# A change to a kernel

A Trainium2 kernel in Tile for eight cores. Each change is traced through the code before it is run; then its result is given, and at the end why.

## The inputs

From the reference program:

~~~python
kernel_name = 'mk_adj_resnorm_d1_adj_r2_9a4d7a'
_drawn_inputs = setup_float32
def setup_float32(seed: int=0):
    np.random.seed(seed)
    _w = jnp.asarray
    def _rec_inputs():
        import jax
        import jax.numpy as jnp
        _gk = jax.random.key(0)
        x = -0.0005207 + 1.001 * jax.random.normal(jax.random.fold_in(_gk, 1), (8, 1024, 64), jnp.float32)
        _a = jax.random.bernoulli(jax.random.fold_in(_gk, 2), 0.0078125, (1024, 1024))
        _a = jnp.logical_or(_a, jnp.swapaxes(_a, -1, -2))
        _a = jnp.logical_or(_a, jnp.eye(1024, dtype=bool))
        _af = _a.astype(jnp.float32)
        _af = _af * jax.random.uniform(jax.random.fold_in(_gk, 3), (1024, 1024), jnp.float32, 0.05, 1)
        adj = _af
        return (x, adj)
    x, adj = _rec_inputs()
    def _L0_gnn_setup():
        import jax, jax.numpy as jnp
        import numpy as np
        B, N, C_IN, C_OUT = (16, 1024, 64, 64)
        key = jax.random.key(0)
        ks = jax.random.split(key, 7)
        scale = 1.0 / np.sqrt(C_IN)
        return {'x': jax.random.normal(ks[0], (B, N, C_IN), dtype=jnp.float32), 'adj': jax.random.uniform(ks[1], (N, N), dtype=jnp.float32), 'Wq': jax.random.normal(ks[2], (C_OUT, C_IN), dtype=jnp.float32) * scale, 'bq': jax.random.normal(ks[3], (C_OUT,), dtype=jnp.float32) * scale, 'Wk': jax.random.normal(ks[4], (C_OUT, C_IN), dtype=jnp.float32) * scale, 'bk': jax.random.normal(ks[5], (C_OUT,), dtype=jnp.float32) * scale, 'Wv': jax.random.normal(ks[6], (C_OUT, C_IN), dtype=jnp.float32) * scale}
    _L0_gnn_all = _L0_gnn_setup()
    _L0_gnn_in = {k: v for k, v in _L0_gnn_all.items() if k in ('Wq', 'bq', 'Wk', 'bk', 'Wv')}
    del _L0_gnn_all
    return {'x': x, 'adj': adj, 'L0_gnn_Wq': _L0_gnn_in['Wq'], 'L0_gnn_bq': _L0_gnn_in['bq'], 'L0_gnn_Wk': _L0_gnn_in['Wk'], 'L0_gnn_bk': _L0_gnn_in['bk'], 'L0_gnn_Wv': _L0_gnn_in['Wv']}
def setup_float32(seed=0):
    import zlib
    import numpy as np
    out = dict(_drawn_inputs(seed))
    spreads = {}
    factors = {}
    for name, (base, spread) in spreads.items():
        noise = np.random.default_rng([zlib.crc32(name.encode()), seed]).standard_normal(out[name].shape)
        drawn = base * np.exp(spread * noise) if base else spread * noise
        out[name] = jnp.asarray(drawn.astype(out[name].dtype))
    for name, factor in factors.items():
        out[name] = (out[name] * factor).astype(out[name].dtype)
    return out
def setup_inputs():
    return {k: jnp.asarray(v).astype(jnp.bfloat16) for k, v in setup_float32(0).items()}
~~~

## The kernel

This version passes the check below.

~~~python
from concourse import bass, mybir
from concourse.replica_groups import get_dma_mask_from_physical, logical_to_physical_core_id
from concourse.libnrt import PhysicalAddress
BF = mybir.dt.bfloat16
F32 = mybir.dt.float32
ALU = mybir.AluOpType
ACT = mybir.ActivationFunctionType
AX = mybir.AxisListType
ENG = mybir.EngineType
def input_shard_spec():
    return {}
def route_to_rank0(arm):
    dst = logical_to_physical_core_id(arm.logical - arm.logical % 8)
    return PhysicalAddress.from_phys(dst), get_dma_mask_from_physical(arm.pa.phys, dst)
def batch_of(rank):
    return rank & 1 | (rank & 2) << 1 | (rank & 4) >> 1
def kernel(tc, ins, outs):
    nc = tc.nc
    LIMIT = 1e30
    VECTOR_SUMS = (0, 1, 4)
    out = outs[0]
    x, adj = ins["x"], ins["adj"]
    wq_d, wk_d, wv_d, bk_d = (ins["L0_gnn_" + n] for n in ("Wq", "Wk", "Wv", "bk"))
    groups = [list(range(8))]
    with (
        tc.sbuf_pool(name="sb", bufs=1) as sb,
        tc.psum_pool(name="ps_s", bufs=3) as ps_s,
        tc.psum_pool(name="ps_m", bufs=2) as ps_m,
    ):
        xb = sb.tile([128, 8, 64], BF, name="xb")
        adjr = sb.tile([128, 1024], BF, name="adjr")
        X = sb.tile([128, 8, 8, 64], BF, name="X")
        w = sb.tile([128, 3, 64], BF, name="w")
        bk = sb.tile([128, 1], BF, name="bk")
        nc.scalar.dma_start(out=w[0:64, 1], in_=wq_d[:, :])
        adj_v = adj.rearrange("(p r) k -> r p k", r=8)
        for arm in tc.SwitchCoreId([ENG.SP], n=128):
            rank = arm.logical % 8
            nc.sync.dma_start(out=xb[:], in_=x[batch_of(rank)].rearrange("(p t) c -> p t c", t=8))
            nc.sync.dma_start(out=w[0:64, 0], in_=wk_d[:, :])
            nc.sync.dma_start(out=bk[0:64], in_=bk_d[:].unsqueeze(1))
            nc.sync.dma_start(out=adjr[:], in_=adj_v[rank])
        for i in (0, 2, 1, 3):
            b = batch_of(2 * i)
            nc.sync.dma_start(out=X[:, 2 * i:2 * i + 2], in_=x.rearrange("b (p t) c -> p b t c", t=8)[:, b:b + 2])
        ident = sb.tile([128, 128], BF, name="ident")
        nc.gpsimd.memset(ident[:], 0.0)
        nc.gpsimd.affine_select(out=ident[:], in_=ident[:], compare_op=ALU.not_equal, fill=1.0,
                                base=0, pattern=[[-1, 128]], channel_multiplier=1)
        cen = sb.tile([64, 64], BF, name="cen")
        nc.gpsimd.memset(cen[:], -1.0 / 64)
        nc.gpsimd.affine_select(out=cen[:], in_=cen[:], compare_op=ALU.not_equal, fill=63.0 / 64,
                                base=0, pattern=[[-1, 64]], channel_multiplier=1)
        cen2 = sb.tile([128, 128], BF, name="cen2")
        nc.gpsimd.memset(cen2[:], 0.0)
        nc.gpsimd.memset(cen2[0:64, 0:64], -1.0 / 64)
        nc.gpsimd.memset(cen2[64:128, 64:128], -1.0 / 64)
        nc.gpsimd.affine_select(out=cen2[:], in_=cen2[:], compare_op=ALU.not_equal, fill=63.0 / 64,
                                base=0, pattern=[[-1, 128]], channel_multiplier=1)
        sq = [sb.tile([128, 4, 65], F32, name=f"sq{h}") for h in range(2)]
        for h in range(2):
            nc.gpsimd.memset(sq[h][:, :, 64], 1e-5)
        nc.gpsimd.dma_start(out=w[0:64, 2], in_=wv_d[:, :])
        wvc = sb.tile([128, 128], BF, name="wvc")
        nc.gpsimd.memset(wvc[:], 0.0)
        warm = sb.tile([128, 512], BF, name="warm")
        ones = sb.tile([128, 128], BF, name="ones")
        nc.gpsimd.memset(ones[:], 1.0)
        M = sb.tile([128, 128], BF, name="M")
        gb = sb.tile([128, 1], F32, name="gb")
        xT = sb.tile([128, 512], BF, name="xT")
        gT = sb.tile([128, 1024], BF, name="gT")
        aT = sb.tile([128, 8, 128], BF, name="aT")
        tsend = sb.tile([128, 8, 64], BF, name="tsend")
        tT = sb.tile([128, 2, 128], BF, name="tT")
        td = sb.tile([128, 4, 64], BF, name="td")
        flat = [sb.tile([128, 256], F32, name=f"flat{h}") for h in range(2)]
        eps = sb.tile([128, 1], F32, name="eps")
        nc.gpsimd.memset(eps[:], 1e-5)
        tlast = sb.tile([128, 64], F32, name="tlast")
        trecv = sb.tile([128, 8, 64], BF, name="trecv")
        P = sb.tile([128, 8, 1024], BF, name="P")
        nmax = sb.tile([128, 8], F32, name="nmax")
        rsum = sb.tile([128, 8], F32, name="rsum")
        rinv = sb.tile([128, 8], F32, name="rinv")
        ts = sb.tile([128, 8, 64], BF, name="ts")
        copy = sb.tile([128, 1024], BF, name="copy")
        junk = sb.tile([128, 1024], BF, name="junk")
        S = {}
        def scores(r):
            if r not in S:
                S[r] = ps_s.tile([128, 1024], F32, tag="S", name="S")
            at = 128 * (0, 1, 4, 5, 2, 3, 6, 7)[r]
            for h in range(2):
                rows = slice(64 * h, 64 * h + 64)
                nc.tensor.matmul(S[r][:, 512 * h:512 * h + 512], lhsT=gT[rows, at:at + 128], rhs=xT[rows, :],
                                 start=True, stop=True)
        def rowmax(r):
            nc.vector.tensor_reduce(nmax[:, r:r + 1], S[r][:, 0:128], axis=AX.X, op=ALU.max, negate=True)
        def exps(r):
            nc.scalar.activation(P[:, r], S[r][:], ACT.Exp, bias=nmax[:, r:r + 1],
                                 accum_out=None if r in VECTOR_SUMS else rsum[:, r:r + 1])
        def rowsum(r):
            nc.vector.tensor_scalar(out=junk[:], in0=P[:, r], scalar1=1.0, scalar2=0.0, op0=ALU.mult, op1=ALU.add,
                                    accum_out=rsum[:, r:r + 1])
        def scale(eng, r):
            eng.tensor_scalar(out=ts[:, r], in0=trecv[:, r], scalar1=rinv[:, r:r + 1], scalar2=None, op0=ALU.mult)
        def norm(eng, r0, r1):
            nc.vector.reciprocal(rinv[:, r0:r1], rsum[:, r0:r1])
            for r in range(r0, r1):
                scale(eng, r)
        def pv(r, last=3, lhs=ts, rhs=None):
            for h in range(2):
                nc.tensor.matmul(U[64 * h:64 * h + 64, :], lhsT=lhs[:, r], rhs=(P[:, r] if rhs is None else rhs)[:, 512 * h:512 * h + 512],
                                 start=r == 0, stop=r == last)
        with tc.manual_schedule(engines={ENG.PE, ENG.Activation, ENG.DVE}):
            nc.scalar.preload_act_table_set("natural_log_exp_and_others")
            nc.vector.memset(warm[:], 0.0)
            pz = ps_m.tile([128, 512], F32, tag="m", name="pz")
            def fill(dst, n, cols=512):
                for _ in range(n):
                    nc.tensor.matmul(dst[:, 0:cols], lhsT=warm[:, 0:128], rhs=warm[:, 0:cols], start=True, stop=True)
            fill(pz[:], 4)
            fill(pz[:], 1, 256)
            px = [ps_s.tile([128, 2, 512], BF, tag="S", name=f"px{i}") for i in range(2)]
            def transpose_x(i):
                for t in range(4):
                    half = slice(64 * (t // 2), 64 * (t // 2) + 64)
                    nc.tensor.transpose(px[i][half, 0, 128 * (t % 2):128 * (t % 2) + 128], xb[:, 4 * i + t], ident[:])
                nc.vector.tensor_copy(out=xT[:, 256 * i:256 * i + 256], in_=px[i][:, 0, 0:256])
            transpose_x(0)
            pm = ps_s.tile([128, 2, 512], F32, tag="S", name="pm")
            for h in range(2):
                half = slice(64 * h, 64 * h + 64)
                nc.tensor.matmul(pm[half, 0, 0:64], lhsT=w[0:64, 0], rhs=w[0:64, 1], start=True, stop=True)
            nc.scalar.copy(M[:].rearrange("p (a b) -> p a b", a=2), pm[:, 0, 0:64].unsqueeze(1).broadcast_to([128, 2, 64]))
            transpose_x(1)
            for h in range(2):
                half = slice(64 * h, 64 * h + 64)
                nc.tensor.matmul(pm[half, 1, 0:1], lhsT=w[0:64, 1], rhs=bk[0:64], start=True, stop=True)
            nc.scalar.copy(gb[:], pm[:, 1, 0:1])
            pg0 = ps_m.tile([128, 512], F32, tag="m", name="pg0")
            nc.tensor.matmul(pg0[:, 0:128], lhsT=M[0:64, :], rhs=xT[0:64, 0:128], start=True, stop=True)
            nc.vector.tensor_scalar(out=gT[:, 0:128], in0=pg0[:, 0:128], scalar1=gb[:], scalar2=None, op0=ALU.add)
            pg = [ps_s.tile([128, 512], F32, tag="S", name=f"pg{i + 1}") for i in range(2)]
            nc.tensor.matmul(pg[0][:, 0:384], lhsT=M[0:64, :], rhs=xT[0:64, 128:512], start=True, stop=True)
            nc.tensor.matmul(pg[1][:], lhsT=M[64:128, :], rhs=xT[64:128, :], start=True, stop=True)
            nc.vector.tensor_scalar(out=gT[:, 128:512], in0=pg[0][:, 0:384], scalar1=gb[:], scalar2=None, op0=ALU.add)
            nc.scalar.activation(gT[:, 512:1024], pg[1][:], ACT.Identity, bias=gb[:])
            nc.tensor.matmul(pg0[:, 128:256], lhsT=gT[0:64, 0:128], rhs=xT[0:64, 0:128], start=True, stop=True)
            nc.vector.tensor_reduce(nmax[:, 0:1], pg0[:, 128:256], axis=AX.X, op=ALU.max, negate=True)
            scores(0)
            ad = adjr[:].rearrange("p (q t) -> p t q", t=8)
            pa = []
            def transpose_adj(i):
                pa.append(ps_m.tile([128, 4, 128], BF, tag="m", name=f"pa{i}"))
                for t in range(4):
                    nc.tensor.transpose(pa[i][:, t], ad[:, 4 * i + t], ident[:])
            exps(0)
            scores(1)
            rowmax(1)
            scores(2)
            exps(1)
            transpose_adj(0)
            rowmax(2)
            rowsum(0)
            nc.vector.tensor_copy(out=aT[:, 0:4], in_=pa[0][:])
            transpose_adj(1)
            nc.vector.tensor_copy(out=aT[:, 4:8], in_=pa[1][:])
            pt = [ps_m.tile([128, 512], F32, tag="m", name=f"pt{i}") for i in range(2)]
            part = [slice(0, 6), slice(6, 8)]
            def tmat(i):
                for t in range(8):
                    nc.tensor.matmul(pt[i][:, 0:64 * (part[i].stop - part[i].start)], lhsT=aT[:, t], rhs=X[:, part[i], t, :],
                                     start=t == 0, stop=t == 7)
            def evacuate_t(i):
                nc.vector.tensor_copy(out=tsend[:, part[i]].rearrange("p r f -> p (r f)"),
                                      in_=pt[i][:, 0:64 * (part[i].stop - part[i].start)])
            scores(3)
            rowmax(3)
            exps(2)
            scores(4)
            rowsum(1)
            rowmax(4)
            exps(3)
            tmat(0)
            nc.vector.reciprocal(rinv[:, 0:1], rsum[:, 0:1])
            nc.vector.tensor_scalar(out=copy[:], in0=P[:, 0], scalar1=rinv[:, 0:1], scalar2=None, op0=ALU.mult)
            evacuate_t(0)
            scores(5)
            rowmax(5)
            tmat(1)
            evacuate_t(1)
            with tc.collective(replica_groups=groups, shared_outs=[trecv[:]], sems=1) as cc:
                inc = cc.remote_dma_broadcast_einops(trecv[:], tsend[:], remote_sem=cc.sems[0],
                                                     rearrange="R P S F -> S P R F")
                cc.wait_inc(cc.sems[0], inc, acquire=[trecv[:]])
            pw = ps_m.tile([128, 512], F32, tag="m", name="pw")
            for h in range(2):
                half = slice(64 * h, 64 * h + 64)
                nc.tensor.matmul(pw[half, 0:64], lhsT=w[0:64, 2], rhs=cen[:], start=True, stop=True)
            tt = ps_m.tile([128, 1024], BF, tag="m", name="tt")
            U = ps_m.tile([128, 512], F32, tag="m", name="U")
            tp = ps_m.tile([128, 4, 64], F32, tag="m", name="tp")
            halves = [slice(0, 64), slice(64, 128)]
            def residual(h):
                for c in range(2):
                    at = 128 * (2 * h + c)
                    for half in halves:
                        nc.tensor.matmul(po[h][half, c], lhsT=xT[:, at + half.start:at + half.stop], rhs=cen2[:],
                                         start=c == 0, stop=False, skip_group_check=True)
            for half in halves:
                nc.vector.tensor_copy(out=wvc[half, half], in_=pw[half, 0:64])
            scores(6)
            rowmax(6)
            exps(4)
            nc.vector.reciprocal(rinv[:, 1:4], rsum[:, 1:4])
            exps(5)
            scores(7)
            rowmax(7)
            exps(6)
            rowsum(4)
            po = [ps_s.tile([128, 2, 2, 64], F32, tag="S", name=f"po{h}") for h in range(2)]
            residual(0)
            for j in range(2):
                for i in range(2):
                    nc.tensor.transpose(tt[halves[i], 128 * j:128 * j + 128], trecv[:, 4 + 2 * j + i], ident[:])
            scale(nc.vector, 1)
            scale(nc.gpsimd, 2)
            scale(nc.vector, 3)
            nc.vector.tensor_copy(out=tT[:].rearrange("p j m -> p (j m)"), in_=tt[:, 0:256])
            pv(0, lhs=trecv, rhs=copy)
            pv(1)
            for j in range(2):
                for half in halves:
                    nc.tensor.matmul(tp[half, 2 * j:2 * j + 2].rearrange("p r f -> p (r f)"), lhsT=tT[:, j, half], rhs=wvc[:], start=True, stop=True)
            pv(2)
            pv(3)
            residual(1)
            exps(7)
            def direct(r, h):
                for c in range(2):
                    for l in range(2):
                        n = 512 * l + 128 * (2 * h + c)
                        nc.tensor.matmul(po[h][:, c, l], lhsT=P[:, r, n:n + 128], rhs=td[:, r - 4], start=False, stop=False, skip_group_check=True)
            def project(h):
                for c in range(2):
                    nc.tensor.matmul(po[h][:, c].rearrange("p l f -> p (l f)"), lhsT=uT[h][:, 128 * c:128 * c + 128], rhs=wvc[:],
                                     start=False, stop=False, skip_group_check=True)
            uT = [sb.tile([128, 256], BF, name=f"uT{h}") for h in range(2)]
            nc.vector.reciprocal(rinv[:, 4:7], rsum[:, 4:7])
            nc.vector.tensor_copy(out=tlast[:], in_=tp[:, 3])
            nc.vector.tensor_tensor(out=td[:, 0:3], in0=tp[:, 0:3], in1=rinv[:, 4:7].unsqueeze(2).broadcast_to([128, 3, 64]), op=ALU.mult)
            for r in range(4, 7):
                direct(r, 0)
            for h in range(2):
                nc.scalar.copy(uT[h][:], U[:, 256 * h:256 * h + 256])
            project(0)
            fine = sb.tile([128, 8], BF, name="fine")
            count = sb.tile([1, 1], mybir.dt.int32, name="count")
            safe = ps_s.tile([128, 1024], F32, tag="S", name="safe")
            nc.vector.reciprocal(rinv[:, 7:8], rsum[:, 7:8])
            nc.vector.tensor_scalar(out=fine[:], in0=rsum[:], scalar1=LIMIT, scalar2=None, op0=ALU.is_le)
            nc.vector.tensor_scalar(out=td[:, 3], in0=tlast[:], scalar1=rinv[:, 7:8], scalar2=None, op0=ALU.mult)
            direct(7, 0)
            nc.tensor.matmul(safe[:, 0:8], lhsT=ones[:], rhs=fine[:], start=True, stop=True)
            nc.vector.tensor_reduce(count[:], safe[0:1, 0:8], axis=AX.X, op=ALU.min)
            for r in range(4, 7):
                direct(r, 1)
            project(1)
            direct(7, 1)
            every = sb.tile([128, 2, 8, 256], BF, name="every")
            yo = [sb.tile([128, 256], BF, name=f"yo{h}") for h in range(2)]
            var = [sb.tile([128, 4], F32, name=f"var{h}") for h in range(2)]
            lnv = [sb.tile([128, 4], F32, name=f"lnv{h}") for h in range(2)]
            rstd = [sb.tile([128, 4], F32, name=f"rstd{h}") for h in range(2)]
            ov = out.rearrange("b (p h t) c -> h p b (t c)", h=2, t=4)
            with tc.collective(replica_groups=groups, shared_outs=[every[:]], sems=4) as cc:
                def squares(h):
                    return po[h][:].rearrange("p c l f -> p (c l) f")
                def square(h):
                    nc.scalar.activation(sq[h][:, :, 0:64], po[h][:].rearrange("p c l f -> p (c l) f"), ACT.Square, scale=0.125)
                    nc.vector.tensor_reduce(var[h][:], sq[h][:], axis=AX.X, op=ALU.add)
                def square_vector(h):
                    nc.scalar.activation(sq[h][:, 2:4, 0:64], po[h][:, 1], ACT.Square, scale=0.125)
                def square_scalar(h):
                    for l in range(2):
                        nc.scalar.activation(sq[h][:, l, 0:64], po[h][:, 0, l], ACT.Square, scale=0.125, accum_out=var[h][:, l:l + 1])
                    nc.scalar.activation(lnv[h][:, 0:2], var[h][:, 0:2], ACT.Ln, bias=eps[:])
                def reduce(h):
                    nc.vector.tensor_reduce(var[h][:, 2:4], sq[h][:, 2:4], axis=AX.X, op=ALU.add)
                    nc.scalar.activation(lnv[h][:, 2:4], var[h][:, 2:4], ACT.Ln)
                def rsqrt(h):
                    nc.scalar.activation(rstd[h][:], lnv[h][:], ACT.Exp, scale=-0.5)
                def output(eng, h, z):
                    eng.tensor_tensor(out=yo[h][:].rearrange("p (l c f) -> p c l f", l=2, c=2), in0=z,
                                      in1=rstd[h][:].rearrange("p (c l) -> p c l", c=2).unsqueeze(3).broadcast_to([128, 2, 2, 64]), op=ALU.mult)
                square_vector(0)
                square_scalar(0)
                reduce(0)
                square_vector(1)
                rsqrt(0)
                output(nc.vector, 0, po[0][:])
                square_scalar(1)
                reduce(1)
                rsqrt(1)
                output(nc.vector, 1, po[1][:])
                ok = nc.values_load(count[:], engines=[ENG.PE, ENG.Activation, ENG.Pool, ENG.DVE])
                with tc.If(ok < 128):
                    for r in range(8):
                        S[r] = safe
                        scores(r)
                        nc.vector.tensor_reduce(nmax[:, r:r + 1], safe[:], axis=AX.X, op=ALU.max, negate=True)
                        exps(r)
                        if r in VECTOR_SUMS:
                            rowsum(r)
                        norm(nc.vector, r, r + 1)
                        pv(r, last=7)
                    for h in range(2):
                        nc.scalar.copy(uT[h][:], U[:, 256 * h:256 * h + 256])
                        residual(h)
                        project(h)
                        square(h)
                        nc.scalar.activation(lnv[h][:], var[h][:], ACT.Ln)
                        rsqrt(h)
                        nc.vector.tensor_copy(out=flat[h][:], in_=po[h][:].rearrange("p c l f -> p (c l f)"))
                        output(nc.gpsimd, h, flat[h][:].rearrange("p (c l f) -> p c l f", c=2, l=2))
                for arm in tc.SwitchCoreId([ENG.Pool, ENG.SP], n=128):
                    rank = arm.logical % 8
                    if not rank:
                        cc.wait_entry_barrier(synchronizes=[every[:]])
                    if rank:
                        pa0, mask = route_to_rank0(arm)
                        b = batch_of(rank)
                        for h in range(2):
                            cc.remote_dma(every[:, h, b], yo[h][:], remote_sem=cc.sems[b // 4 * 2 + h],
                                          pid=pa0.pnc, routing_id=pa0.rid, dma_engine_mask=mask)
                    else:
                        n_inc = [0, 0]
                        for s in range(1, 8):
                            a = logical_to_physical_core_id(arm.logical + s)
                            n_inc[batch_of(s) // 4] += get_dma_mask_from_physical(a, arm.pa.phys).bit_count()
                        for h in range(2):
                            (nc.gpsimd if h else nc.sync).dma_start(out=ov[h][:, 0], in_=yo[h][:])
                            for k in range(2):
                                slots = slice(4 * k + (k == 0), 4 * k + 4)
                                cc.wait_inc(cc.sems[2 * k + h], n_inc[k], acquire=[every[:, h, slots]])
                                nc.sync.dma_start(out=ov[h][:, slots], in_=every[:, h, slots])
~~~

## The check

Each version is built for the chip and then run in the instruction-level simulator with its race detector on. The run must end, and the outputs must be finite and agree with the reference within bounds. A version can fail by a data race, a semaphore race, a deadlock, NaN or inf, wrong values, a read of memory that it has not written, or a refusal by the build. The simulator fills memory that was never written with NaN and refuses most reads of bytes that still belong to an earlier tile. Tile gives a tile its slot at its first write; tiles of one tag take their slots in the order in which the code first writes them, while other ready work may be reordered; a deadlock over slots is found when the kernel is built.

## Change 1, to the kernel above

~~~diff
--- before.py
+++ after.py
@@ -57,9 +57,7 @@
         nc.gpsimd.memset(cen2[64:128, 64:128], -1.0 / 64)
         nc.gpsimd.affine_select(out=cen2[:], in_=cen2[:], compare_op=ALU.not_equal, fill=63.0 / 64,
                                 base=0, pattern=[[-1, 128]], channel_multiplier=1)
-        sq = [sb.tile([128, 4, 65], F32, name=f"sq{h}") for h in range(2)]
-        for h in range(2):
-            nc.gpsimd.memset(sq[h][:, :, 64], 1e-5)
+        sq = [sb.tile([128, 4, 64], F32, name=f"sq{h}") for h in range(2)]
         nc.gpsimd.dma_start(out=w[0:64, 2], in_=wv_d[:, :])
         wvc = sb.tile([128, 128], BF, name="wvc")
         nc.gpsimd.memset(wvc[:], 0.0)
@@ -207,7 +205,7 @@
                 for c in range(2):
                     at = 128 * (2 * h + c)
                     for half in halves:
-                        nc.tensor.matmul(po[h][half, c], lhsT=xT[:, at + half.start:at + half.stop], rhs=cen2[:],
+                        nc.tensor.matmul(po[h][half, c, 0:128], lhsT=xT[:, at + half.start:at + half.stop], rhs=cen2[:],
                                          start=c == 0, stop=False, skip_group_check=True)
             for half in halves:
                 nc.vector.tensor_copy(out=wvc[half, half], in_=pw[half, 0:64])
@@ -220,7 +218,7 @@
             rowmax(7)
             exps(6)
             rowsum(4)
-            po = [ps_s.tile([128, 2, 2, 64], F32, tag="S", name=f"po{h}") for h in range(2)]
+            po = [ps_s.tile([128, 2, 512], F32, tag="S", name=f"po{h}") for h in range(2)]
             residual(0)
             for j in range(2):
                 for i in range(2):
@@ -242,10 +240,10 @@
                 for c in range(2):
                     for l in range(2):
                         n = 512 * l + 128 * (2 * h + c)
-                        nc.tensor.matmul(po[h][:, c, l], lhsT=P[:, r, n:n + 128], rhs=td[:, r - 4], start=False, stop=False, skip_group_check=True)
+                        nc.tensor.matmul(po[h][:, c, 64 * l:64 * l + 64], lhsT=P[:, r, n:n + 128], rhs=td[:, r - 4], start=False, stop=False, skip_group_check=True)
             def project(h):
                 for c in range(2):
-                    nc.tensor.matmul(po[h][:, c].rearrange("p l f -> p (l f)"), lhsT=uT[h][:, 128 * c:128 * c + 128], rhs=wvc[:],
+                    nc.tensor.matmul(po[h][:, c, 0:128], lhsT=uT[h][:, 128 * c:128 * c + 128], rhs=wvc[:],
                                      start=False, stop=False, skip_group_check=True)
             uT = [sb.tile([128, 256], BF, name=f"uT{h}") for h in range(2)]
             nc.vector.reciprocal(rinv[:, 4:7], rsum[:, 4:7])
@@ -271,40 +269,40 @@
             direct(7, 1)
             every = sb.tile([128, 2, 8, 256], BF, name="every")
             yo = [sb.tile([128, 256], BF, name=f"yo{h}") for h in range(2)]
+            z = [sb.tile([128, 128], F32, name=f"z{h}") for h in range(2)]
             var = [sb.tile([128, 4], F32, name=f"var{h}") for h in range(2)]
             lnv = [sb.tile([128, 4], F32, name=f"lnv{h}") for h in range(2)]
             rstd = [sb.tile([128, 4], F32, name=f"rstd{h}") for h in range(2)]
             ov = out.rearrange("b (p h t) c -> h p b (t c)", h=2, t=4)
             with tc.collective(replica_groups=groups, shared_outs=[every[:]], sems=4) as cc:
-                def squares(h):
-                    return po[h][:].rearrange("p c l f -> p (c l) f")
-                def square(h):
-                    nc.scalar.activation(sq[h][:, :, 0:64], po[h][:].rearrange("p c l f -> p (c l) f"), ACT.Square, scale=0.125)
-                    nc.vector.tensor_reduce(var[h][:], sq[h][:], axis=AX.X, op=ALU.add)
+                def block(h):
+                    return po[h][:, :, 0:128].rearrange("p c (l f) -> p c l f", l=2)
                 def square_vector(h):
-                    nc.scalar.activation(sq[h][:, 2:4, 0:64], po[h][:, 1], ACT.Square, scale=0.125)
+                    nc.vector.tensor_copy(out=z[h][:], in_=po[h][:, 1, 0:128])
+                    for l in range(2):
+                        zl = z[h][:, 64 * l:64 * l + 64]
+                        nc.vector.scalar_tensor_tensor(out=sq[h][:, 2 + l], in0=zl, scalar=1.0 / 64, in1=zl, op0=ALU.mult, op1=ALU.mult,
+                                                       accum_out=var[h][:, 2 + l:3 + l])
                 def square_scalar(h):
                     for l in range(2):
-                        nc.scalar.activation(sq[h][:, l, 0:64], po[h][:, 0, l], ACT.Square, scale=0.125, accum_out=var[h][:, l:l + 1])
-                    nc.scalar.activation(lnv[h][:, 0:2], var[h][:, 0:2], ACT.Ln, bias=eps[:])
-                def reduce(h):
-                    nc.vector.tensor_reduce(var[h][:, 2:4], sq[h][:, 2:4], axis=AX.X, op=ALU.add)
-                    nc.scalar.activation(lnv[h][:, 2:4], var[h][:, 2:4], ACT.Ln)
+                        nc.scalar.activation(sq[h][:, l], block(h)[:, 0, l], ACT.Square, scale=0.125, accum_out=var[h][:, l:l + 1])
+                def log(h):
+                    nc.scalar.activation(lnv[h][:], var[h][:], ACT.Ln, bias=eps[:])
                 def rsqrt(h):
                     nc.scalar.activation(rstd[h][:], lnv[h][:], ACT.Exp, scale=-0.5)
                 def output(eng, h, z):
                     eng.tensor_tensor(out=yo[h][:].rearrange("p (l c f) -> p c l f", l=2, c=2), in0=z,
                                       in1=rstd[h][:].rearrange("p (c l) -> p c l", c=2).unsqueeze(3).broadcast_to([128, 2, 2, 64]), op=ALU.mult)
+                square_scalar(0)
                 square_vector(0)
-                square_scalar(0)
-                reduce(0)
+                log(0)
+                rsqrt(0)
+                square_scalar(1)
                 square_vector(1)
-                rsqrt(0)
-                output(nc.vector, 0, po[0][:])
-                square_scalar(1)
-                reduce(1)
+                output(nc.vector, 0, block(0))
+                log(1)
                 rsqrt(1)
-                output(nc.vector, 1, po[1][:])
+                output(nc.vector, 1, block(1))
                 ok = nc.values_load(count[:], engines=[ENG.PE, ENG.Activation, ENG.Pool, ENG.DVE])
                 with tc.If(ok < 128):
                     for r in range(8):
@@ -320,10 +318,11 @@
                         nc.scalar.copy(uT[h][:], U[:, 256 * h:256 * h + 256])
                         residual(h)
                         project(h)
-                        square(h)
-                        nc.scalar.activation(lnv[h][:], var[h][:], ACT.Ln)
+                        square_scalar(h)
+                        square_vector(h)
+                        log(h)
                         rsqrt(h)
-                        nc.vector.tensor_copy(out=flat[h][:], in_=po[h][:].rearrange("p c l f -> p (c l f)"))
+                        nc.vector.tensor_copy(out=flat[h][:].rearrange("p (c n) -> p c n", c=2), in_=po[h][:, :, 0:128])
                         output(nc.gpsimd, h, flat[h][:].rearrange("p (c l f) -> p c l f", c=2, l=2))
                 for arm in tc.SwitchCoreId([ENG.Pool, ENG.SP], n=128):
                     rank = arm.logical % 8
~~~

### Trace

1. The hunks, in order.
   - `sq` goes from `[128, 4, 65]` to `[128, 4, 64]` F32, and the memset of column 64 goes.
   - `residual` writes `po[h][half, c, 0:128]`; its `start=c == 0` is unchanged.
   - `po` goes from `[128, 2, 2, 64]` to `[128, 2, 512]` F32, tag `"S"`.
   - `direct` and `project` use the new indices.
   - `z` is new: two tiles `[128, 128]` F32.
   - `block` replaces `squares`; `square` and `reduce` go. `square_vector` becomes a vector copy plus two `scalar_tensor_tensor` with `accum_out`. `log` takes all four columns with `bias=eps[:]`.
   - The main sequence is reordered, and the fallback inside `tc.If` is adapted.

2. `sq` without the extra column. That column added 1e-5 to the sum in the old reduce. The new `log` uses `bias=eps[:]` for all four columns, and `eps` is filled by `nc.gpsimd.memset(eps[:], 1e-5)` well before. Every column of `var` is now a plain mean square, so eps enters once. The accounting agrees.

3. Space. An `"S"` slot was already sized by `S[r]`, `[128, 1024]` F32 = 4096 bytes = two banks. The new `po` is 2 * 512 * 4 = 4096 bytes, the same. Three such slots take 6 banks and `ps_m` takes 2, so 8 of 8 as before. In SBUF `z` adds 2 * 512 bytes and `sq` shrinks by 32 bytes: small growth.

4. Where the `po` elements now lie. Before, `po[h]` was 256 fp32 = 1024 bytes, all within one bank, with c = 0 at columns 0 to 127 and c = 1 at columns 128 to 255. Now c = 0 starts at byte 0 (first bank) and c = 1 at byte 2048 (second bank). Each matmul output of 128 columns still stays within one bank.

5. The start flag under this layout. `residual(h)` runs:
   - c = 0, half 0: partitions 0 to 63, first bank, `start=True`.
   - c = 0, half 1: partitions 64 to 127, first bank, `start=True`.
   - c = 1, half 0 and half 1: second bank, `start=False`.
   
   The Trainium skill's PSUM page states that a first-flag matmul clears the written bits over the whole 2 KiB bank holding its output, only that bank, on the quadrants it writes. In the old layout the c = 0 matmul therefore cleared the bits of the c = 1 columns too, so the c = 1 matmul overwrote. In the new layout nothing in `residual` clears the second bank.

6. Does any other instruction clear the second bank for `po`? `direct` and `project` both have `start=False`. `skip_group_check=True` stands on all three, so the group check does not stop it. No memset of `po` is printed; zero data would also have made it safe, but there is none.

7. What state does that bank hold? First writes under tag `"S"`, in code order: `px0`, `pm`, `px1`, `pg1`, `pg2`, `S[0]` to `S[7]`, `po0`, `po1`, `safe`. With three slots, `po0` and `po1` take slots left by score tiles; in plain rotation `po0` is the 14th and follows the 11th, `S[5]`, and `po1` follows `S[6]`. Whichever score tile preceded, `scores(r)` with h = 1 writes `S[r][:, 512:1024]` with `start=True` on all 128 partitions: all 512 columns of the second bank get their bits set. Evacuation by `exps` on the scalar engine and `rowmax` on the vector engine does not touch bits, as that page also states.

8. So the c = 1 matmul of `residual(0)` finds set bits on columns 0 to 127 of the second bank and adds to the raw scores of the earlier tile. `project` and the `direct` calls add further. The final `po[h][:, 1, 0:128]` is right value + old score.

9. Size of the error. Wk and Wq entries have a spread near 1/8, so an entry of `M` has a spread near sqrt(64)/64 = 1/8, and a score one near sqrt(64 * 64)/8 = 8. The residual is centred x, of order 1. The stale term dominates c = 1, and the normalisation then rescales mostly garbage. Half of each core's output rows are wrong, far beyond rounding. All terms are finite, and `var` is positive, so no NaN arises here.

10. Could it be met as a refused read instead? The old bytes do belong to another tile when the accumulation uses them. The matmul's operands are `xT` and `cen2`; `po` is its destination, and by the time the vector or scalar engine reads `po`, the matmul has written those bytes under `po`. Whether the accumulate counts as a read of the older tile is not shown by the printed lines, so that remains a second possibility. The slot held written scores, so never-written NaN does not enter.

11. New vector operands. `tensor_copy` has one PSUM input and an SBUF output. `scalar_tensor_tensor` reads `zl` twice, both SBUF from partition 0, so quadrants agree; `var` columns 2 and 3 come from its `accum_out`, columns 0 and 1 from the scalar engine's. All are written before `log(h)`. The scale 1/64 equals 0.125 squared.

12. Bank sharing in the tail. `square_scalar(h)` reads the first bank and `square_vector(h)` the second, so the two engines are on different banks; `output` reads both on the vector engine, and Tile orders same-bank pairs. `output`'s parameter `z` merely shadows the list. `block(h)` gives `[128, 2, 2, 64]`, matching `yo` and the broadcast `rstd`.

13. Semaphores and the collective are untouched: `yo` keeps its shape and `n_inc` its counts. The `tc.If` branch reuses `residual` with the same flag, and would add to even older sums, but it is not needed for the failure.

14. Forecast: the unreset second bank is certain on every schedule, since the tag's slots all held score tiles. It should surface as finite wrong values in the c = 1 half, with a refused read of another tile's bytes as the less likely form.

Verdict before the run: it gives wrong values (chance of passing: 3 in 100).

### Result

The version read memory that it had not written, or went out of bounds.

~~~text
concourse.bass_interp.WorkerFailure: Worker process crashed during simulation: 1 (exit code 1), 2 (exit code 1), 3 (exit code 1), 4 (exit code 1), 5 (exit code 1), 6 (exit code 1), 7 (exit code 1), 8 (exit code 1)
Worker 1 raised RuntimeError: Attempt to read data for psum tensor po0_801 (id: 24) accessed memory that's potentially conflicting with
- S_762 (line 90, id: 17)
(The other workers' errors are in this exception's `raised`, and on stderr.)
~~~

## Trying a fix

Steps 5 to 8 found this fault, and step 10 named this form of it. Worker 1's message has the accumulation into `po0_801` (id 24) reading bytes of `S_762` (id 17), a score tile allocated at line 90. Each bank's first `residual` matmul must start its own group.

~~~diff
--- before.py
+++ after.py
@@ -207,5 +207,5 @@
                     for half in halves:
                         nc.tensor.matmul(po[h][half, c, 0:128], lhsT=xT[:, at + half.start:at + half.stop], rhs=cen2[:],
-                                         start=c == 0, stop=False, skip_group_check=True)
+                                         start=True, stop=False, skip_group_check=True)
             for half in halves:
                 nc.vector.tensor_copy(out=wvc[half, half], in_=pw[half, 0:64])
~~~

Each `residual` matmul is now the first of its bank and partition half, so it overwrites columns 0 to 127 and sets their bits. `direct` and `project` then add, and no later start touches either bank, since c = 0 and c = 1 lie 2048 bytes apart. The call in the `tc.If` branch is mended too. Space stays at 8 banks. The remaining risk is the untested `scalar_tensor_tensor` accumulation or the reordered tail, hidden so far by the first fault. Chance of passing: 90 in 100.

The patched version passed the check.

The pass confirms the repair and lets `scalar_tensor_tensor` and the reordered tail through; the patched version was not run on a chip. The patch cures the fault and gives up nothing of the change. "No later start touches either bank" holds for the main path only: in the `tc.If` branch `residual` starts both banks again, as it should. The result does not show whether that branch ran.

## Why change 1 failed

The rule comes from the Trainium skill's PSUM page: a start matmul clears written bits only in its own 2 KiB bank and the quadrants it writes. Without that flag a matmul adds wherever bits are set.

In the passing kernel `po` took 1024 bytes of one bank, so the c = 0 start cleared the c = 1 columns too. A chip would be harmed: by the same page it would add old scores and raise no error (not run).

The trace in hindsight. Step 10 went wrong in judging the form: "Whether the accumulate counts as a read of the older tile is not shown by the printed lines". Step 8 had already found that the c = 1 matmul "adds to the raw scores of the earlier tile", and adding requires reading the destination. The check's text says that the simulator refuses most reads of bytes that still belong to an earlier tile. Together these place a refusal at the first such matmul, before any output could be compared, so step 14's ranking should have been reversed.

Step 13 is loose too: in the fallback the c = 1 matmul would add to `po`'s own main-path sums, not "even older sums", since the fallback scores go to `safe`. The deciding steps 4 to 8 hold, and the patched version bears them out.

To carry over. When a PSUM accumulator is spread from one bank over two, check that each bank, on every quadrant written, gets its own first matmul with `start=True`, or that its accumulated columns are set to zero beforehand and no matmul there carries the flag. Treat a non-start matmul onto bits that the slot's previous tile left set, where the new tile has not yet written those bytes, as a read of that tile, which this checker refuses before values are compared.
